# A change to a kernel

A Trainium2 kernel in raw Bass. Each change is traced through the code before it is run; then its result is given, and at the end why.

## The inputs

From the reference program:

~~~python
kernel_name = 'mk_early_fusion_embed_d1_tok_img512_r4_e080c5'
~~~

The reference program's inputs, by name, type and shape:

~~~text
x: float32 [16, 32, 32, 29]
x_txt: int32 [16, 77]
L0_tok_W: float32 [29, 128]
L0_txt_pos_table: float32 [512, 128]
L0_txt_nest_table: float32 [16, 128]
L0_txt_seg_table: float32 [8, 128]
L0_txt_W: float32 [384, 128]
L0_attn_kernel: float32 [24, 128, 64]
L0_attn_head_kernel: float32 [512, 128]
L0_ffn_ln_scale: float32 [128]
L0_ffn_ln_bias: float32 [128]
L0_ffn_shared_in_w: float32 [512, 128]
L0_ffn_shared_out_w: float32 [128, 256]
L0_ffn_shared_out_b: float32 [128]
L0_ffn_expert_in_w: float32 [512, 128]
L0_ffn_expert_out_weight: float32 [8, 128, 256]
L0_ffn_expert_out_bias: float32 [8, 128]
L0_ffn_group_gate_w: float32 [2, 128]
L0_ffn_expert_gate_w: float32 [8, 128]
L0_ffn_group_bias: float32 [2]
L0_ffn_expert_bias: float32 [8]
~~~

## The kernel

This version passes the check below. Parts that the changes do not touch are left out, as marked.

~~~python
from contextlib import ExitStack
import numpy as np
import concourse.bass as bass
from concourse import mybir
from concourse.alu_op_type import AluOpType as ALU
F32 = mybir.dt.float32
F32R = mybir.dt.float32r
I32 = mybir.dt.int32
ACT = mybir.ActivationFunctionType
AX = mybir.AxisListType
P = 128
B, HW, F = 16, 1024, 29
TXT = 77
T = HW + TXT
TP = T + 1
IMG = HW // P
NT = IMG + 1
TW = NT * P
D = 128
H, DH = 8, 64
PAIRS = H // 2
CHUNK = 368
CHUNKS = [(0, CHUNK), (CHUNK, CHUNK), (2 * CHUNK, TP - 2 * CHUNK)]
NC = len(CHUNKS)
STEPS = NC * NT
ALL = PAIRS * STEPS
GW = 3 * P
E, EG, HID = 8, 4, 256
KC = HID // P
HALF = H * DH // 2
EPS = 1e-5
NEST, SEG = 16, 8
LANES = 4
SB = 3
NP = 3
PROJ = [4 + j for j in range(NT)]
STATS, TURN, GATE, WEIGHTS = 13, 18, 22, 25
EMBED = 59
MAXROW = 23
STORE = 102
PAUSE = ("pause",)
DIV = 4
def rows(t):
    return P if t < IMG else TXT
def queries(j):
    return P if j < IMG else TP - IMG * P
LOAD = {"v": (48, 0, 36), "qk": (48, 95, 130), "max": (16, 50, 0), "maxrow": (10, 50, 0), "sum": (65, 0, 36),
        "proj": (88, 20, 0), "turn1": (30, 50, 50), "turn2": (30, 0, 50), "gate": (60, 180, 0),
        "count": (30, 0, 50), "up": (48, 60, 20), "upx": (48, 60, 36), "shared": (66, 20, 0),
        "expert": (135, 155, 0), "turnx": (20, 0, 40), "embed": (90, 70, 0)}
STEP = (130, 0, 70)
JOB = {"invert": 63, "scale": 45, "split": 50, "statistics": 90, "moments": 130, "rank": 200, "weights": 200}
EVEN_MAX, EVEN_V, EVEN_POST = (0, 1, 0), (1, 0, 0), (1, 0.5, 0)
def projections(p):
    return [("qk", p, "kq"[n % 2], n // 2) for n in range(2 * NC)]
def maxima(p):
    units, first_need, seen = [], {}, set()
    for n in range(1, 2 * NC):
        c0, cw = CHUNKS[(n - 1) // 2]
        new = [("max", p, i, j, c) for i in range(2) for j in range(NT) for c in range(n // 2 + 1)
               if j * P + queries(j) <= c0 + cw and (i, j, c) not in seen]
        seen |= {u[2:] for u in new}
        first_need[new[0]] = projections(p)[0 if n == 1 else n:n + 1]
        units += new
    return units, first_need
def load(u):
    return LOAD["upx" if u[0] == "up" and u[2:] == (1, u[3], 1) else u[0]]
def plan(attn, post, prep):
    at = [[] for _ in range(ALL)]
    used = [list(STEP) if attn else [0, 0, 0] for _ in range(ALL)]
    def job(s, name):
        used[s][1] += JOB[name]
    def put(s, u):
        at[s].append(u)
        used[s] = [a + b for a, b in zip(used[s], load(u))]
        if u[0] == "sum":
            for part in range(DIV):
                job(s + 1 + part, "invert")
            job(s + 1 + DIV, "scale")
        if load(u) == LOAD["upx"]:
            job(s + 2, "split")
    def fill(units, first, last, weights):
        def weighted(loads):
            return sum(w * x for w, x in zip(weights, loads))
        def place(level):
            s, backlog, places = first, 0, []
            for u in units:
                while s <= last and (u == PAUSE or weighted(used[s]) + backlog >= level):
                    backlog = max(0, backlog + weighted(used[s]) - level)
                    s += 1
                    if u == PAUSE:
                        break
                if s > last:
                    return None
                if u != PAUSE:
                    places.append((s, u))
                    backlog += weighted(load(u))
            return places
        level = 50
        while place(level) is None:
            level += 2
        for s, u in place(level):
            put(s, u)
    if attn:
        for q in range(PAIRS * NC - 1):
            put(NT * (q + 1) + 2, ("sum", q))
    if post:
        put(1, ("sum", PAIRS * NC - 1))
        for j in range(NT):
            put(PROJ[j], ("proj", j))
        for g in range(3):
            job(PROJ[3 * g + 2] + 1, "statistics")
            put(TURN + g, ("turn2", g))
        job(STATS, "moments")
        put(GATE, ("gate",))
        job(GATE + 1, "rank")
        job(WEIGHTS, "weights")
        put(WEIGHTS + 2, ("count",))
    if prep:
        put(EMBED, ("turnx",))
        for g in range(2):
            put(EMBED + 1 + g, ("embed", g))
        for g in range(2):
            job(EMBED + 2 + g, "statistics")
        job(EMBED + 4, "moments")
        for g in range(3):
            put(EMBED + 11 + g, ("turn1", g))
    for p in range(PAIRS):
        if (attn and p < PAIRS - 1) or (prep and p == PAIRS - 1):
            nxt = (p + 1) % PAIRS
# ... lines 131 to 139 left out
        units = []
# ... lines 141 to 147 left out
class Segment:
    def __init__(self, attn, post, prep, before):
        self.attn, self.post, self.prep = attn, post, prep
        self.ends = post
        self.at = plan(attn, post, prep)
        self.before = before
# ... lines 154 to 156 left out
        for units in self.at:
# ... lines 158 to 163 left out
    def after(self, times):
        return [b + times * u for b, u in zip(self.before, self.uses)]
    def value(self, it, u):
        k = self.bank[u]
        return it * self.uses[k] + self.before[k] + self.order[u]
def fusion_kernel(nc, x, x_txt, tok_w, pos, nest, seg, txt_w, attn_w, head_w, ln_scale, ln_bias,
                  sh_in, sh_out, sh_out_b, ex_in, ex_out, ex_out_b, group_w, expert_w,
                  group_b, expert_b, pe_table, out):
    ctx = ExitStack()
    text_dram = nc.dram_tensor("text_rows", (B, TXT, D), F32, kind="Internal").ap()
    resid_dram = nc.dram_tensor("resid_rows", (B, P, NT * D), F32, kind="Internal").ap()
    def sb(stack, name, shape, dt=F32):
        return stack.enter_context(nc.sbuf_tensor(name, shape, dt))
    def sem(name):
        return ctx.enter_context(nc.semaphore(name))
    scores = ctx.enter_context(nc.psum_tensor("scores", [P, SB, 512], F32))
    o_ps = ctx.enter_context(nc.psum_tensor("o_ps", [P, 512], F32))
    work = ctx.enter_context(nc.psum_tensor("work", [P, LANES, 512], F32))
# ... lines 182 to 187 left out
    wo = sb(ctx, "wo", [P, PAIRS, D])
# ... lines 189 to 208 left out
    with ExitStack() as tmp:
# ... lines 210 to 235 left out
        N_ZEROED = 4
        @block.gpsimd
        def _(pool):
            nc.gpsimd.memset(ident[:], 0.0).then_inc(s_pool, 1)
            pool.wait_ge(s_pool, 1)
            nc.gpsimd.affine_select(out=ident[:], in_=ident[:], compare_op=ALU.not_equal, fill=1.0,
                                    base=0, pattern=[[-1, P]], channel_multiplier=1).then_inc(s_pool, 1)
            nc.gpsimd.iota(iota_e[:], pattern=[[1, NEST]], base=0, channel_multiplier=0,
                           allow_small_or_imprecise_dtypes=True).then_inc(s_pool, 1)
        @block.sync
        def _(sp):
# ... lines 247 to 257 left out
            sp.dma_start(attn_raw[:], attn_w.rearrange("a p n -> p a n")).then_inc(raw_loaded, 16)
            sp.dma_start(wo[:], head_w.rearrange("(a p) n -> p a n", p=P)).then_inc(raw_loaded, 16)
            sp.dma_start(ln_cols[:, 0:1], ln_scale.rearrange("(p a) -> p a", a=1)).then_inc(raw_loaded, 16)
            sp.dma_start(ln_cols[:, 1:2], ln_bias.rearrange("(p a) -> p a", a=1)).then_inc(raw_loaded, 16)
# ... lines 262 to 277 left out
        NG = len(groups)
# ... lines 279 to 311 left out
        @block.scalar
        def _(act):
            act.wait_ge(raw_loaded, 16 * 28)
            v = attn_raw[:].rearrange("p (h w) n -> p w h n", w=3)
            nc.scalar.copy(wqk_hi[:, 0], v[:, 0])
            nc.scalar.copy(wqk_hi[:, 1], v[:, 1])
            nc.scalar.copy(wv_hi[:].rearrange("p (h n) -> p h n", h=H), v[:, 2]).then_inc(s_hi, 1)
            for g, group in enumerate(groups):
                act.wait_ge(s_turned, 12 + g)
                w = work[:, g % LANES, :]
                if g < 2:
                    nc.scalar.copy(up_hi[:, g].rearrange("p a n -> p (a n)"), w).then_inc(s_hi, 1)
                    continue
                for i in range(len(group)):
# ... lines 326 to 331 left out
        def _(dve):
# ... lines 333 to 338 left out
            def then(ins):
                done[0] += 1
                ins.then_inc(chain, 1)
                dve.wait_ge(chain, done[0])
            dve.wait_ge(loaded, 16)
            dve.wait_ge(zeroed, N_ZEROED)
# ... lines 345 to 384 left out
            for g in range(4):
                dve.wait_ge(s_turned, 8 + g)
                nc.vector.tensor_tensor(text_h[:, 4 * g:4 * g + 4, :],
                                        work[0:TXT, g, :].rearrange("p (a b) -> p a b", a=4),
                                        base[:].unsqueeze(1).broadcast_to((TXT, 4, D)), ALU.add).then_inc(s_taken, 1)
            for g, group in enumerate(groups):
                dve.wait_ge(s_hi, 2 + g)
                w = work[:, g % LANES, :]
                if g < 2:
                    nc.vector.tensor_tensor(up_lo[:, g].rearrange("p a n -> p (a n)"), w,
                                            up_hi[:, g].rearrange("p a n -> p (a n)"), ALU.subtract).then_inc(s_taken, 1)
                    continue
                for i in range(len(group)):
                    m = 4 * (g - 2) + i
                    e, k = m // KC, m % KC
# ... lines 400 to 407 left out
            nc.vector.tensor_tensor(wv_lo[:].rearrange("p (h n) -> p h n", h=H), v[:, 2],
                                    wv_hi[:].rearrange("p (h n) -> p h n", h=H), ALU.subtract)
    yt_hi = sb(ctx, "yt_hi", [P, TW], F32R)
    yt_lo = sb(ctx, "yt_lo", [P, TW], F32R)
    q_a = [[sb(ctx, f"q_a{r}{i}", [P, TP], F32R) for i in range(2)] for r in range(2)]
    k_a = [[sb(ctx, f"k_a{r}{i}", [P, TP], F32R) for i in range(2)] for r in range(2)]
    q_b = [[sb(ctx, f"q_b{r}{i}", [P, TP], F32R) for i in range(2)] for r in range(2)]
    k_b = [[sb(ctx, f"k_b{r}{i}", [P, TP], F32R) for i in range(2)] for r in range(2)]
    values = sb(ctx, "values", [P, NT, H * DH])
    probs = sb(ctx, "probs", [P, NP, 2, CHUNK])
    sums = sb(ctx, "sums", [P, 2, 2, CHUNK])
    heads_t = sb(ctx, "heads_t", [P, PAIRS, TW])
    part_max = sb(ctx, "part_max", [P, 2 * NT, NC])
    neg_max = sb(ctx, "neg_max", [P, 2 * NT])
    max_rows = sb(ctx, "max_rows", [2 * NT, P], F32R)
    h_in = sb(ctx, "h_in", [P, NT, D])
    h_out = sb(ctx, "h_out", [P, NT, D])
    normed = sb(ctx, "normed", [P, NT * D])
    x_t = normed[:, 0:2 * P]
    counts = sb(ctx, "counts", [P, 12, 32])
    counts_t = sb(ctx, "counts_t", [P, 3 * P])
    flat_hi = sb(ctx, "flat_hi", [P, GW], F32R)
    flat_lo = sb(ctx, "flat_lo", [P, GW], F32R)
    hid = sb(ctx, "hid", [P, 2, KC, GW])
    hid_hi = sb(ctx, "hid_hi", [P, KC, GW], F32R)
# ... lines 433 to 440 left out
    rstd = [sb(ctx, f"rstd_{n}", [P, NT]) for n in range(2)]
    shift = [sb(ctx, f"shift_{n}", [P, NT]) for n in range(2)]
    logits = sb(ctx, "logits", [P, NT, 2 + E])
    g_on = sb(ctx, "g_on", [P, 2, NT])
    e_sel = sb(ctx, "e_sel", [P, NT, EG])
    e_tmp = sb(ctx, "e_tmp", [P, NT, EG])
    e_exp = sb(ctx, "e_exp", [P, NT, EG])
    e_max = sb(ctx, "e_max", [P, NT])
    rank = sb(ctx, "rank", [P, NT, EG])
    beats = sb(ctx, "beats", [P, 3, NT, 3])
    four = sb(ctx, "four", [P, EG])
    den = sb(ctx, "den", [P, 2, NT])
    comb = sb(ctx, "comb", [P, NT, E])
    filled = [sem(f"work_filled{k}") for k in range(LANES)]
    drained = [sem(f"work_drained{k}") for k in range(LANES)]
    x_loaded = sem("x_loaded")
    seeded = sem("seeded")
    resid_stored = sem("resid_stored")
    resid_loaded = sem("resid_loaded")
    out_stored = sem("out_stored")
    max_loaded = sem("max_loaded")
    scores_ready = sem("scores_ready")
    probs_ready = sem("probs_ready")
    probs_used = sem("probs_used")
    sums_done = sem("sums_done")
    heads_out = sem("heads_out")
    heads_scaled = sem("heads_scaled")
    qk_hi = sem("qk_hi")
# ... lines 469 to 484 left out
    PREPARED = 2
# ... lines 486 to 493 left out
    epi = Segment(False, True, False, last.after(1))
    def wait(eng, s, v):
        if not isinstance(v, int) or v > 0:
            eng.wait_ge(s, v)
    def wait_filled(eng, seg, it, u):
        wait(eng, filled[seg.bank[u]], seg.value(it, u))
    def wait_drained(eng, seg, it, *units):
        for k in range(LANES):
            of_bank = [u for u in units if seg.bank[u] == k]
            if of_bank:
                wait(eng, drained[k], seg.value(it, max(of_bank, key=seg.order.get)))
    def wait_bank(eng, seg, it, u, *needed):
        wait(eng, drained[seg.bank[u]], seg.value(it, u) - 1)
        wait_drained(eng, seg, it, *[n for n in needed if seg.bank[n] != seg.bank[u]])
    def run(eng, step):
        def iteration(seg, it, b):
            for s in range(ALL):
                step(seg, it, b, s)
        iteration(pro, 0, -1)
        iteration(first, 0, 0)
        with eng.Fori(1, B - 1) as b:
            iteration(loop, b - 1, b)
        iteration(last, 0, B - 1)
        iteration(epi, 0, B)
    def cut(s):
        return s // STEPS, s % STEPS // NT, s % NT
    def summed(s):
        return (NT - 1) * (s // NT) + max(s % NT, 1)
    block = ctx.enter_context(nc.Block())
    @block.tensor
    def _(pe):
        def needs(u):
            if u in (("v", 0, 0), ("qk", 0, "k", 0)):
                return [("turn1", g) for g in range(3)]
            if u[0] == "max":
                return max_needs.get(u, [])
            if u[0] == "gate":
                return [("turn2", g) for g in range(3)]
            if u[0] == "shared":
                return [("up", u[1] // 3, 0, k, 1) for k in range(KC)] + [("count",)]
            if u[0] == "embed":
                return [("turnx",)]
            return []
        def unit(seg, it, b, u):
            k, kind = seg.bank[u], u[0]
# ... lines 539 to 553 left out
            elif kind == "max":
                _, p, i, j, c = u
                c0, cw = CHUNKS[c]
                n = queries(j)
                mm = nc.tensor.matmul(w[0:n, 0:cw], q_a[p % 2][i][:, j * P:j * P + n],
                                      k_a[p % 2][i][:, c0:c0 + cw], start=True, stop=True)
            elif kind == "maxrow":
                pe.wait_ge(max_ready, PAIRS * b + (u[1] - 1) % PAIRS + 2)
                mm = nc.tensor.transpose(w[0:2 * NT, 0:P], neg_max[:], ident[:])
            elif kind == "sum":
                q = u[1]
                bb = b - 1 if q == PAIRS * NC - 1 else b
                pe.wait_ge(sums_done, (NT - 1) * (PAIRS * NC * bb + q + 1))
                cw = CHUNKS[q % NC][1]
                for i in range(2):
                    mm = nc.tensor.matmul(w[64 * i:64 * i + 64, 0:cw], ones[:], sums[:, q % 2, i, 0:cw],
                                          start=True, stop=True)
            elif kind == "proj":
                j = u[1]
                if j == 0:
                    pe.wait_ge(heads_scaled, PAIRS * NC * b - 1)
                if (j + 1) * P > CHUNKS[-1][0] and j * P <= CHUNKS[-1][0]:
                    pe.wait_ge(heads_scaled, PAIRS * NC * b)
                for p in range(PAIRS):
                    mm = nc.tensor.matmul(w[:, 0:D], heads_t[:, p, j * P:(j + 1) * P], wo[:, p, :],
                                          start=(p == 0), stop=(p == PAIRS - 1))
            elif kind in ("turn1", "turn2"):
                g, n = u[1], int(kind == "turn2")
                item = b - 1 if n else b + 1
                pe.wait_ge(norm_ready[n], NT * item + 3 * g + 3)
                for j in range(3):
                    mm = nc.tensor.transpose(w[:, j * P:(j + 1) * P],
                                             normed[:, (3 * g + j) * P:(3 * g + j + 1) * P], ident[:])
            elif kind == "gate":
                for j in range(NT):
                    mm = nc.tensor.matmul(w[:, j * (2 + E):(j + 1) * (2 + E)], normed[:, j * P:(j + 1) * P],
                                          gate_w[:], start=True, stop=True)
            elif kind == "count":
                pe.wait_ge(counted, b)
                for g in range(3):
                    mm = nc.tensor.transpose(w[:, g * P:(g + 1) * P],
                                             counts[:, 4 * g:4 * g + 4, :].rearrange("p a n -> p (a n)"), ident[:])
            elif kind == "up":
# ... lines 597 to 618 left out
            elif kind == "turnx":
# ... lines 620 to 622 left out
                for g in range(2):
                    mm = nc.tensor.transpose(w[:, g * P:(g + 1) * P],
                                             counts[:, 4 * g:4 * g + 4, :].rearrange("p a n -> p (a n)"), ident[:])
            elif kind == "embed":
                g = u[1]
                mm = nc.tensor.matmul(w, x_t[:, g * P:(g + 1) * P], tok_blocks[:].rearrange("p a n -> p (a n)"),
                                      start=True, stop=True)
            mm.then_inc(filled[k], 1)
        def score(seg, b, s):
            p, c, t = cut(s)
            if s % STEPS == 0:
                pe.wait_ge(max_loaded, 64 * (PAIRS * b + p + 1))
            c0, cw = CHUNKS[c]
            n = rows(t)
            for i in range(2):
                h = 2 * s + i
                wait(pe, probs_ready, 2 * ALL * b + h - SB + 1)
                o = scores[0:n, h % SB, 0:cw]
                nc.tensor.matmul(o, k_a[p % 2][i][:, t * P:t * P + n], q_a[p % 2][i][:, c0:c0 + cw],
                                 start=True, stop=False)
                nc.tensor.matmul(o, k_b[p % 2][i][:, t * P:t * P + n], q_b[p % 2][i][:, c0:c0 + cw],
                                 start=False, stop=True).then_inc(scores_ready, 1)
        def weigh(seg, it, b, s):
            p, c, t = cut(s)
            pe.wait_ge(probs_ready, 2 * (ALL * b + s + 1))
            if s == 0:
                for k in range(LANES):
                    wait(pe, drained[k], it * seg.uses[k] + seg.before[k])
            if s == ALL // 2:
                wait_drained(pe, seg, it, *[("v", 1, j) for j in range(NT)])
            if t == 0:
                wait(pe, heads_out, PAIRS * NC * b + s // NT)
            cw, n = CHUNKS[c][1], rows(t)
            for i in range(2):
                h = 2 * p + i
                mm = nc.tensor.matmul(o_ps[64 * i:64 * i + 64, 0:cw], values[0:n, t, h * DH:(h + 1) * DH],
                                      probs[0:n, s % NP, i, 0:cw], start=(t == 0), stop=(t == NT - 1))
            mm.then_inc(probs_used, 1)
        def step(seg, it, b, s):
            units = seg.at[s]
            if seg.attn:
                score(seg, b, s)
            if s == 0 and seg.ends:
                weigh(seg, it, b - 1, ALL - 1)
            if seg.attn and s > 0:
                early = len(units) // 2 if s % NT else 0
                for u in units[:early]:
                    unit(seg, it, b, u)
                units = units[early:]
                weigh(seg, it, b, s - 1)
            for u in units:
                unit(seg, it, b, u)
        pe.wait_ge(prepared, PREPARED)
        run(pe, step)
    @block.scalar
    def _(act):
        def unit(seg, it, b, u):
            k, kind = seg.bank[u], u[0]
            w = work[:, k, :]
            if kind not in ("v", "qk", "sum", "turn1", "turn2", "count", "up", "turnx") or (kind == "up" and u[4]):
                return
            wait_filled(act, seg, it, u)
            if kind == "v":
                _, half, j = u
                wait(act, probs_used, ALL * b if half else ALL * b + ALL // 2)
                nc.scalar.copy(values[:, j, half * HALF:(half + 1) * HALF], w[:, 0:HALF]).then_inc(drained[k], 1)
            elif kind == "qk":
                _, p, what, c = u
                c0, cw = CHUNKS[c]
                for i in range(2):
                    src = w[64 * i:64 * i + 64, 0:cw]
                    a, z = (k_a, k_a) if what == "k" else (q_a, q_b)
                    nc.scalar.copy(a[p % 2][i][0:64, c0:c0 + cw], src)
                    o = 64 if what == "k" else 0
                    nc.scalar.copy(z[p % 2][i][o:o + 64, c0:c0 + cw], src).then_inc(qk_hi, 1)
            elif kind == "sum":
                q = u[1]
                cw = CHUNKS[q % NC][1]
                nc.scalar.copy(sums[:, q % 2, 0, 0:cw], w[:, 0:cw]).then_inc(drained[k], 1)
            elif kind == "turn1":
                g = u[1]
                nc.scalar.copy(yt_hi[:, g * GW:(g + 1) * GW], w[:, 0:GW]).then_inc(yt_hi_ready, 1)
            elif kind == "turn2":
                g = u[1]
                nc.scalar.activation(normed[:, g * GW:(g + 1) * GW], w[:, 0:GW], ACT.Identity,
                                     bias=ln_cols[:, 1:2], scale=ln_cols[:, 0:1]).then_inc(drained[k], 1)
            elif kind == "count":
                nc.scalar.copy(counts_t[:], w[:, 0:3 * P]).then_inc(drained[k], 1)
            elif kind == "turnx":
                nc.scalar.copy(x_t, w[:, 0:2 * P]).then_inc(drained[k], 1)
            elif kind == "up":
                _, c, path, k2, half = u
                nc.scalar.activation(hid[:, path, k2, :], w[:, 0:GW], ACT.Tanh, scale=0.5).then_inc(tanh_ready, 1)
        def normalise(n, item, src, g):
            act.wait_ge(shift_ready[n], item + 1)
            for j in range(3 * g, 3 * g + 3):
                nc.scalar.activation(normed[:, j * D:(j + 1) * D], src[:, j, :], ACT.Identity,
                                     bias=shift[n][:, j:j + 1], scale=rstd[n][:, j:j + 1]).then_inc(norm_ready[n], 1)
        def heads(seg, it, b, q):
            act.wait_ge(probs_used, ALL * b + NT * (q + 1))
            if q < NC and seg.post:
                wait_filled(act, seg, it, ("proj", 3 * q + 2))
            c0, cw = CHUNKS[q % NC]
            nc.scalar.copy(heads_t[:, q // NC, c0:c0 + cw], o_ps[:, 0:cw]).then_inc(heads_out, 1)
        def step(seg, it, b, s):
            if seg.attn:
                p, c, t = cut(s)
                wait(act, probs_used, ALL * b + s - NP + 1)
                if not isinstance(b, int) or b > 0 or s >= NP:
                    wait(act, sums_done, (NT - 1) * PAIRS * NC * b + summed(s - NP))
                cw, n = CHUNKS[c][1], rows(t)
                for i in range(2):
                    h = 2 * s + i
                    act.wait_ge(scores_ready, 2 * ALL * b + h + 1)
                    nc.scalar.activation(probs[0:n, s % NP, i, 0:cw], scores[0:n, h % SB, 0:cw], ACT.Exp,
                                         scale=DH ** -0.5).then_inc(probs_ready, 1)
                if t == 0 and s > 0:
                    heads(seg, it, b, s // NT - 1)
            if s == 0 and seg.ends:
                heads(seg, it, b - 1, PAIRS * NC - 1)
            if seg.post and s == GATE + 2:
                act.wait_ge(sel_ready, b)
                nc.scalar.activation(e_exp[:], e_sel[:], ACT.Exp).then_inc(sel_exp, 1)
            for u in seg.at[s]:
                unit(seg, it, b, u)
            if seg.post and TURN - 2 <= s <= TURN:
                normalise(1, b - 1, h_out, s - TURN + 2)
            if seg.prep and EMBED + 8 <= s <= EMBED + 10:
                normalise(0, b + 1, h_in, s - EMBED - 8)
            for u in seg.at[s - 1] if s > 0 else []:
                if load(u) == LOAD["upx"]:
                    wait_drained(act, seg, it, u)
                    nc.scalar.copy(hid_hi[:, u[3], :], hid[:, 1, u[3], :]).then_inc(hid_hi_ready, 1)
        act.wait_ge(prepared, PREPARED)
        run(act, step)
    @block.vector
    def _(dve):
        done = [0]
        inverted = {}
        def then(ins):
            done[0] += 1
            ins.then_inc(s_chain, 1)
            dve.wait_ge(s_chain, done[0])
        def unit(seg, it, b, u):
            k, kind = seg.bank[u], u[0]
# ... lines 768 to 794 left out
            elif kind == "maxrow":
                wait(dve, max_loaded, 64 * (PAIRS * b + (u[1] - 1) % PAIRS + 1))
                nc.vector.tensor_copy(max_rows[:], w[0:2 * NT, 0:P]).then_inc(drained[k], 1)
            elif kind == "proj":
                j = u[1]
                dve.wait_ge(resid_loaded, 16 * b)
                nc.vector.tensor_tensor(h_out[:, j, :], w[:, 0:D], h_out[:, j, :], ALU.add).then_inc(drained[k], 1)
            elif kind == "turn1":
                g = u[1]
# ... lines 804 to 806 left out
            elif kind == "gate":
                nc.vector.tensor_tensor(logits[:], w[:, 0:NT * (2 + E)].rearrange("p (a n) -> p a n", a=NT),
                                        gate_b[:].unsqueeze(1).broadcast_to((P, NT, 2 + E)),
                                        ALU.add).then_inc(drained[k], 1)
                wait_drained(dve, seg, it, u)
                choose_group()
# ... lines 813 to 825 left out
            elif kind == "shared":
                t = u[1]
                nc.vector.tensor_tensor(h_out[:, t, :], w[:, 0:D], h_out[:, t, :], ALU.add).then_inc(drained[k], 1)
            elif kind == "expert":
                _, t, g = u
                wait_drained(dve, seg, it, ("expert", t, 0) if g else ("shared", t))
                o = h_out[:, t, :]
                for e in range(EG):
# ... lines 834 to 839 left out
            elif kind == "embed":
                g = u[1]
                wait(dve, seeded, 32 * (b + 2))
                o = h_in[:, 4 * g:4 * g + 4, :].rearrange("p a n -> p (a n)")
                nc.vector.tensor_tensor(o, w, o, ALU.add).then_inc(drained[k], 1)
        def divide(seg, it, b, q, part):
            n = PAIRS * NC * (b - 1 if q == PAIRS * NC - 1 else b) + q
            c0, cw = CHUNKS[q % NC]
            inverse = sums[:, q % 2, 0, :]
            if part == 0:
                wait_drained(dve, seg, it, ("sum", q))
            if part < DIV:
                cols = slice(part * CHUNK // DIV, min((part + 1) * CHUNK // DIV, cw))
                done[0] += 1
                nc.vector.reciprocal(inverse[:, cols], inverse[:, cols]).then_inc(s_chain, 1)
                inverted[q] = done[0]
            else:
                dve.wait_ge(s_chain, inverted[q])
                dve.wait_ge(heads_out, n + 1)
                o = heads_t[:, q // NC, c0:c0 + cw]
                nc.vector.tensor_tensor(o, inverse[:, 0:cw], o, ALU.mult).then_inc(heads_scaled, 1)
        def split_flat(seg, it, c):
            wait_drained(dve, seg, it, ("turn2", c))
            src = normed[:, c * GW:(c + 1) * GW]
            then(nc.vector.tensor_copy(flat_hi[:], src))
            nc.vector.tensor_tensor(flat_lo[:], src, flat_hi[:], ALU.subtract).then_inc(flat_split, 1)
        def statistics(src, tiles):
            for j in tiles:
                ins = nc.vector.bn_stats(stats[:, j, :], src[:, j, :])
            return ins
        def moments(n):
            nc.vector.tensor_tensor(mean2[:], stats[:, :, 1], stats[:, :, 4], ALU.add)
            nc.vector.tensor_tensor(msq[:], stats[:, :, 2], stats[:, :, 5], ALU.add)
            then(nc.vector.tensor_tensor(mdiff[:], stats[:, :, 1], stats[:, :, 4], ALU.subtract))
            nc.vector.tensor_scalar(neg_mean[n][:], mean2[:], -0.5, None, ALU.mult)
            then(nc.vector.scalar_tensor_tensor(out=mdiff[:], in0=mdiff[:], scalar=0.25, in1=mdiff[:],
                                                op0=ALU.mult, op1=ALU.mult))
            ins = nc.vector.scalar_tensor_tensor(out=var[n][:], in0=msq[:], scalar=1.0 / D, in1=mdiff[:],
                                                 op0=ALU.mult, op1=ALU.add)
            then(ins)
            scale, eps = (1.0 + EPS, EPS * EPS) if n else (1.0, EPS)
            nc.vector.tensor_scalar(var[n][:], var[n][:], scale, eps, ALU.mult, ALU.add).then_inc(var_ready[n], 1)
        def choose_group():
            nc.vector.tensor_tensor(g_on[:, 0, :], logits[:, :, 0], logits[:, :, 1], ALU.is_ge)
            then(nc.vector.tensor_tensor(g_on[:, 1, :], logits[:, :, 1], logits[:, :, 0], ALU.is_gt))
            for g, o in ((0, e_tmp), (1, e_sel)):
                ins = nc.vector.tensor_tensor(o[:], logits[:, :, 2 + g * EG:2 + (g + 1) * EG],
                                              g_on[:, g, :].unsqueeze(2).broadcast_to((P, NT, EG)), ALU.mult)
            then(ins)
            then(nc.vector.tensor_tensor(e_sel[:], e_sel[:], e_tmp[:], ALU.add))
            then(nc.vector.tensor_reduce(e_max[:], e_sel[:], AX.X, ALU.max))
        def rank_experts():
            for d in (1, 2, 3):
                nc.vector.tensor_tensor(beats[:, d - 1, :, 0:EG - d], e_sel[:, :, d:], e_sel[:, :, 0:EG - d], ALU.is_gt)
            then(nc.vector.tensor_copy(rank[:], four[:].unsqueeze(1).broadcast_to((P, NT, EG))))
            nc.vector.tensor_tensor(e_sel[:], e_sel[:], e_max[:].unsqueeze(2).broadcast_to((P, NT, EG)),
                                    ALU.subtract).then_inc(sel_ready, 1)
            for d in (1, 2, 3):
                m = beats[:, d - 1, :, 0:EG - d]
                then(nc.vector.tensor_tensor(rank[:, :, 0:EG - d], rank[:, :, 0:EG - d], m, ALU.add))
                then(nc.vector.tensor_tensor(rank[:, :, d:], rank[:, :, d:], m, ALU.subtract))
            then(nc.vector.tensor_scalar(rank[:], rank[:], 1.5, None, ALU.is_lt))
# ... lines 902 to 919 left out
        def step(seg, it, b, s):
            if s == 0:
                if done[0]:
                    nc.vector.sem_clear(s_chain)
                done[0] = 0
            for u in seg.at[s - 2] if s > 1 else []:
                if load(u) == LOAD["upx"]:
                    _, c, _, k2, _ = u
                    dve.wait_ge(hid_hi_ready, 3 * KC * (b - 1) + KC * c + k2 + 1)
                    nc.vector.tensor_tensor(hid_lo[:, k2, :], hid[:, 1, k2, :], hid_hi[:, k2, :],
                                            ALU.subtract).then_inc(hid_split, 1)
            for u in seg.at[s]:
                unit(seg, it, b, u)
            for part in range(DIV + 1):
                for u in seg.at[s - 1 - part] if s > part else []:
                    if u[0] == "sum":
                        divide(seg, it, b, u[1], part)
            if seg.post:
                for g in range(3):
                    if s == PROJ[3 * g + 2] + 1:
                        wait_drained(dve, seg, it, *[("proj", j) for j in range(3 * g, 3 * g + 3)])
                        then(statistics(h_out, range(3 * g, 3 * g + 3)))
                if s == STATS:
                    moments(1)
                if s == TURN + 3:
                    split_flat(seg, it, 0)
                if s == GATE + 1:
                    rank_experts()
                if s == WEIGHTS:
                    weights(b)
            if seg.prep:
                for g in range(2):
                    if s == EMBED + 2 + g:
                        wait_drained(dve, seg, it, ("embed", g))
                        then(statistics(h_in, range(4 * g, 4 * g + 4 + g)))
                if s == EMBED + 4:
                    moments(0)
        nc.vector.sem_clear(s_chain)
        nc.vector.memset(counts[:], 0.0)
        nc.vector.memset(h_in[:, IMG, :], 0.0).then_inc(cleared, 1)
        for r in range(2):
            for i in range(2):
                then(nc.vector.memset(k_b[r][i][64:128, :].bitcast(F32), 0.0))
                nc.vector.memset(k_b[r][i][64:65, :].bitcast(F32), 1.0)
        nc.vector.memset(heads_t[:, :, TP:], 0.0)
        nc.vector.memset(part_max[:], 0.0)
        nc.vector.memset(minus_half[:], -0.5)
        nc.vector.memset(four[:, 0:1], 0.0)
        nc.vector.memset(four[:, 1:2], 1.0)
        nc.vector.memset(four[:, 2:3], 2.0)
        nc.vector.memset(four[:, 3:4], 3.0).then_inc(prepared, 1)
        dve.wait_ge(prepared, PREPARED)
        run(dve, step)
    @block.gpsimd
    def _(pool):
        def root(n, item):
            pool.wait_ge(var_ready[n], item + 1)
            nc.gpsimd.tensor_tensor(rstd[n][:], var[n][:], minus_half[:], ALU.pow).then_inc(rstd_ready[n], 1)
            pool.wait_ge(rstd_ready[n], item + 1)
            nc.gpsimd.tensor_tensor(shift[n][:], neg_mean[n][:], rstd[n][:], ALU.mult).then_inc(shift_ready[n], 1)
        def step(seg, it, b, s):
            if seg.post and s == STATS:
                root(1, b - 1)
            if seg.prep and s == EMBED + 4:
                root(0, b + 1)
            if not seg.attn:
                return
            p, c, t = cut(s)
            if t == 0:
                return
            q = s // NT
            cw, n = CHUNKS[c][1], rows(t)
            pool.wait_ge(probs_ready, 2 * (ALL * b + s + 1))
            acc = sums[0:n, q % 2, :, 0:cw]
            if t == 1:
                if not isinstance(b, int) or b > 0 or q >= 2:
                    pool.wait_ge(heads_scaled, PAIRS * NC * b + q - 1)
                nc.gpsimd.tensor_tensor(acc, probs[:, (s - 1) % NP, :, 0:cw], probs[:, s % NP, :, 0:cw],
                                        ALU.add).then_inc(sums_done, 1)
            else:
                pool.wait_ge(sums_done, (NT - 1) * (PAIRS * NC * b + q) + t - 1)
                nc.gpsimd.tensor_tensor(acc, acc, probs[0:n, s % NP, :, 0:cw], ALU.add).then_inc(sums_done, 1)
        for r in range(2):
            for i in range(2):
                ins = nc.gpsimd.memset(q_b[r][i][64:128, :].bitcast(F32), 0.0)
        ins.then_inc(prepared, 1)
        pool.wait_ge(prepared, PREPARED)
        run(pool, step)
    @block.sync
    def _(sp):
        def wait_then(sem_wait, *args):
            sem_wait(*args)
            sp.sem_inc(sp_passed, 1)
        x_rows = x.rearrange("b h w f -> b (h w) f").rearrange("b (p j) f -> b p j f", j=IMG)
        out_img = out[:, 0:HW, :].rearrange("b (p j) d -> b p j d", j=IMG)
        def seed(n):
            sp.dma_start(h_in[:, 0:IMG, :], pe_table.rearrange("(p j) d -> p j d", j=IMG)).then_inc(seeded, 16)
            sp.dma_start(h_in[0:TXT, IMG, :], text_dram[n]).then_inc(seeded, 16)
        def step(seg, it, b, s):
            if seg.post and s == 0:
                wait_then(sp.wait_ge, resid_stored, 16 * b)
                sp.dma_start(h_out[:].rearrange("p a n -> p (a n)"), resid_dram[b - 1]).then_inc(resid_loaded, 16)
            if seg.prep and s == 30:
                if seg.post:
                    wait_then(wait_drained, sp, seg, it, ("count",))
                sp.dma_start(counts[:, 0:IMG, 0:F], x_rows[b + 1]).then_inc(x_loaded, 16)
                wait_then(wait, sp, norm_ready[0], NT * (b + 1))
                seed(b + 1)
            if seg.prep and s == EMBED + 3:
                wait_then(wait_drained, sp, seg, it, ("embed", 1))
                sp.dma_start(resid_dram[b + 1], h_in[:].rearrange("p a n -> p (a n)")).then_inc(resid_stored, 16)
                wait_then(sp.wait_ge, resid_stored, 16 * (b + 2))
            for u in seg.at[s]:
                if u[0] == "maxrow":
                    wait_then(wait_drained, sp, seg, it, u)
                    for i in range(2):
                        row = q_b[u[1] % 2][i][64:65, :].bitcast(F32)
                        r = i * NT
                        sp.dma_start(row[:, 0:HW].rearrange("p (a n) -> p a n", a=IMG),
                                     max_rows[r:r + IMG, :].bitcast(F32)).then_inc(max_loaded, 16)
                        sp.dma_start(row[:, HW:TP], max_rows[r + IMG:r + NT, 0:TP - HW].bitcast(F32)).then_inc(max_loaded, 16)
            if seg.post and s == STORE:
                wait_then(wait_drained, sp, seg, it, ("expert", NT - 1, 1))
                sp.dma_start(out_img[b - 1], h_out[:, 0:IMG, :]).then_inc(out_stored, 16)
                sp.dma_start(out[b - 1, HW:T, :], h_out[0:TXT, IMG, :]).then_inc(out_stored, 16)
                wait_then(sp.wait_ge, out_stored, 32 * b)
# ... lines 1046 to 1048 left out
_INS = ['x', 'x_txt', 'L0_tok_W', 'L0_txt_pos_table', 'L0_txt_nest_table', 'L0_txt_seg_table', 'L0_txt_W',
# ... lines 1050 to 1053 left out
def position_table():
    position = np.arange(HW, dtype=np.float32)[:, None]
    div_term = np.exp(np.arange(0, D, 2, dtype=np.float32) * np.float32(-np.log(10000.0) / D))
    table = np.zeros((HW, D), dtype=np.float32)
    table[:, 0::2] = np.sin(position * div_term)
    table[:, 1::2] = np.cos(position * div_term)
    return table
def kernel(**inputs):
# ... lines 1062 to 1065 left out
    for name in _INS + ["pe_table"]:
        a = np.ascontiguousarray(inputs[name] if name in inputs else position_table())
        arrays[f"in_{name}_dram"] = a
        args.append(nc.dram_tensor(f"in_{name}_dram", a.shape, mybir.dt.from_np(a.dtype), kind="ExternalInput").ap())
    args.append(nc.dram_tensor("out_0_dram", (B, T, D), F32, kind="ExternalOutput").ap())
# ... lines 1071 to 1074 left out
~~~

## The check

Each version is built for the chip and then run in the instruction-level simulator with its race detector on. The run must end, and the outputs must be finite and agree with the reference within bounds. A version can fail by a data race, a semaphore race, a deadlock, NaN or inf, wrong values, a read of memory that it has not written, or a refusal by the build. The simulator fills memory that was never written with NaN and refuses most reads of bytes that still belong to an earlier tile.

## Change 1, to the kernel above

~~~diff
--- before.py
+++ after.py
@@ -32,7 +32,8 @@
 NEST, SEG = 16, 8
 LANES = 4
 SB = 3
-NP = 3
+NP = 5
+GROUP = 3
 PROJ = [4 + j for j in range(NT)]
 STATS, TURN, GATE, WEIGHTS = 13, 18, 22, 25
 EMBED = 59
@@ -48,7 +49,8 @@
         "proj": (88, 20, 0), "turn1": (30, 50, 50), "turn2": (30, 0, 50), "gate": (60, 180, 0),
         "count": (30, 0, 50), "up": (48, 60, 20), "upx": (48, 60, 36), "shared": (66, 20, 0),
         "expert": (135, 155, 0), "turnx": (20, 0, 40), "embed": (90, 70, 0)}
-STEP = (130, 0, 70)
+SCORE = (66, 0, 70)
+WEIGH = (240, 0, 0)
 JOB = {"invert": 63, "scale": 45, "split": 50, "statistics": 90, "moments": 130, "rank": 200, "weights": 200}
 EVEN_MAX, EVEN_V, EVEN_POST = (0, 1, 0), (1, 0, 0), (1, 0.5, 0)
 def projections(p):
@@ -67,7 +69,10 @@
     return LOAD["upx" if u[0] == "up" and u[2:] == (1, u[3], 1) else u[0]]
 def plan(attn, post, prep):
     at = [[] for _ in range(ALL)]
-    used = [list(STEP) if attn else [0, 0, 0] for _ in range(ALL)]
+    used = [list(SCORE) if attn else [0, 0, 0] for _ in range(ALL)]
+    for s in range(0, ALL, GROUP):
+        if attn:
+            used[s] = [a + w for a, w in zip(used[s], WEIGH)]
     def job(s, name):
         used[s][1] += JOB[name]
     def put(s, u):
@@ -103,7 +108,7 @@
             put(s, u)
     if attn:
         for q in range(PAIRS * NC - 1):
-            put(NT * (q + 1) + 2, ("sum", q))
+            put(NT * (q + 1) + 3, ("sum", q))
     if post:
         put(1, ("sum", PAIRS * NC - 1))
         for j in range(NT):
@@ -416,11 +421,11 @@
     values = sb(ctx, "values", [P, NT, H * DH])
     probs = sb(ctx, "probs", [P, NP, 2, CHUNK])
     sums = sb(ctx, "sums", [P, 2, 2, CHUNK])
-    heads_t = sb(ctx, "heads_t", [P, PAIRS, TW])
+    heads_t = sb(ctx, "heads_t", [P, (PAIRS - 1) * TP + TW])
     part_max = sb(ctx, "part_max", [P, 2 * NT, NC])
     neg_max = sb(ctx, "neg_max", [P, 2 * NT])
     max_rows = sb(ctx, "max_rows", [2 * NT, P], F32R)
-    h_in = sb(ctx, "h_in", [P, NT, D])
+    h_in = heads_t[:, (PAIRS - 1) * TP:].rearrange("p (a n) -> p a n", a=NT)
     h_out = sb(ctx, "h_out", [P, NT, D])
     normed = sb(ctx, "normed", [P, NT * D])
     x_t = normed[:, 0:2 * P]
@@ -447,7 +452,7 @@
     e_exp = sb(ctx, "e_exp", [P, NT, EG])
     e_max = sb(ctx, "e_max", [P, NT])
     rank = sb(ctx, "rank", [P, NT, EG])
-    beats = sb(ctx, "beats", [P, 3, NT, 3])
+    beats = logits[:].rearrange("p a n -> p (a n)")[:, 0:9 * NT].rearrange("p (d a n) -> p d a n", d=3, a=NT)
     four = sb(ctx, "four", [P, EG])
     den = sb(ctx, "den", [P, 2, NT])
     comb = sb(ctx, "comb", [P, NT, E])
@@ -517,6 +522,10 @@
         iteration(epi, 0, B)
     def cut(s):
         return s // STEPS, s % STEPS // NT, s % NT
+    def slot(s):
+        return s // GROUP % 2 * 2 + s % GROUP if s % GROUP < GROUP - 1 else NP - 1
+    def held(s):
+        return GROUP if s % GROUP == GROUP - 1 else 2 * GROUP
     def summed(s):
         return (NT - 1) * (s // NT) + max(s % NT, 1)
     block = ctx.enter_context(nc.Block())
@@ -575,7 +584,7 @@
                 if (j + 1) * P > CHUNKS[-1][0] and j * P <= CHUNKS[-1][0]:
                     pe.wait_ge(heads_scaled, PAIRS * NC * b)
                 for p in range(PAIRS):
-                    mm = nc.tensor.matmul(w[:, 0:D], heads_t[:, p, j * P:(j + 1) * P], wo[:, p, :],
+                    mm = nc.tensor.matmul(w[:, 0:D], heads_t[:, p * TP + j * P:p * TP + (j + 1) * P], wo[:, p, :],
                                           start=(p == 0), stop=(p == PAIRS - 1))
             elif kind in ("turn1", "turn2"):
                 g, n = u[1], int(kind == "turn2")
@@ -642,7 +651,7 @@
                                  start=True, stop=False)
                 nc.tensor.matmul(o, k_b[p % 2][i][:, t * P:t * P + n], q_b[p % 2][i][:, c0:c0 + cw],
                                  start=False, stop=True).then_inc(scores_ready, 1)
-        def weigh(seg, it, b, s):
+        def weigh_one(seg, it, b, s):
             p, c, t = cut(s)
             pe.wait_ge(probs_ready, 2 * (ALL * b + s + 1))
             if s == 0:
@@ -656,20 +665,23 @@
             for i in range(2):
                 h = 2 * p + i
                 mm = nc.tensor.matmul(o_ps[64 * i:64 * i + 64, 0:cw], values[0:n, t, h * DH:(h + 1) * DH],
-                                      probs[0:n, s % NP, i, 0:cw], start=(t == 0), stop=(t == NT - 1))
+                                      probs[0:n, slot(s), i, 0:cw], start=(t == 0), stop=(t == NT - 1))
             mm.then_inc(probs_used, 1)
+        def weigh(seg, it, b, s):
+            for done in range(s - GROUP, s):
+                weigh_one(seg, it, b, done)
         def step(seg, it, b, s):
             units = seg.at[s]
             if seg.attn:
                 score(seg, b, s)
             if s == 0 and seg.ends:
-                weigh(seg, it, b - 1, ALL - 1)
-            if seg.attn and s > 0:
-                early = len(units) // 2 if s % NT else 0
+                weigh(seg, it, b - 1, ALL)
+            if seg.attn and s > 0 and s % GROUP == 0:
+                early = len(units) // 2
                 for u in units[:early]:
                     unit(seg, it, b, u)
                 units = units[early:]
-                weigh(seg, it, b, s - 1)
+                weigh(seg, it, b, s)
             for u in units:
                 unit(seg, it, b, u)
         pe.wait_ge(prepared, PREPARED)
@@ -722,23 +734,26 @@
             act.wait_ge(probs_used, ALL * b + NT * (q + 1))
             if q < NC and seg.post:
                 wait_filled(act, seg, it, ("proj", 3 * q + 2))
+            if q == (PAIRS - 1) * NC and seg.prep:
+                act.wait_ge(resid_stored, 16 * (b + 2))
             c0, cw = CHUNKS[q % NC]
-            nc.scalar.copy(heads_t[:, q // NC, c0:c0 + cw], o_ps[:, 0:cw]).then_inc(heads_out, 1)
+            nc.scalar.copy(heads_t[:, q // NC * TP + c0:q // NC * TP + c0 + cw], o_ps[:, 0:cw]).then_inc(heads_out, 1)
         def step(seg, it, b, s):
             if seg.attn:
                 p, c, t = cut(s)
-                wait(act, probs_used, ALL * b + s - NP + 1)
-                if not isinstance(b, int) or b > 0 or s >= NP:
-                    wait(act, sums_done, (NT - 1) * PAIRS * NC * b + summed(s - NP))
+                back = held(s)
+                wait(act, probs_used, ALL * b + s - back + 1)
+                if not isinstance(b, int) or b > 0 or s >= back:
+                    wait(act, sums_done, (NT - 1) * PAIRS * NC * b + summed(s - back))
                 cw, n = CHUNKS[c][1], rows(t)
                 for i in range(2):
                     h = 2 * s + i
                     act.wait_ge(scores_ready, 2 * ALL * b + h + 1)
-                    nc.scalar.activation(probs[0:n, s % NP, i, 0:cw], scores[0:n, h % SB, 0:cw], ACT.Exp,
+                    nc.scalar.activation(probs[0:n, slot(s), i, 0:cw], scores[0:n, h % SB, 0:cw], ACT.Exp,
                                          scale=DH ** -0.5).then_inc(probs_ready, 1)
-                if t == 0 and s > 0:
+                if t == 1 and s > 1:
                     heads(seg, it, b, s // NT - 1)
-            if s == 0 and seg.ends:
+            if s == 1 and seg.ends:
                 heads(seg, it, b - 1, PAIRS * NC - 1)
             if seg.post and s == GATE + 2:
                 act.wait_ge(sel_ready, b)
@@ -856,7 +871,7 @@
             else:
                 dve.wait_ge(s_chain, inverted[q])
                 dve.wait_ge(heads_out, n + 1)
-                o = heads_t[:, q // NC, c0:c0 + cw]
+                o = heads_t[:, q // NC * TP + c0:q // NC * TP + c0 + cw]
                 nc.vector.tensor_tensor(o, inverse[:, 0:cw], o, ALU.mult).then_inc(heads_scaled, 1)
         def split_flat(seg, it, c):
             wait_drained(dve, seg, it, ("turn2", c))
@@ -961,7 +976,6 @@
             for i in range(2):
                 then(nc.vector.memset(k_b[r][i][64:128, :].bitcast(F32), 0.0))
                 nc.vector.memset(k_b[r][i][64:65, :].bitcast(F32), 1.0)
-        nc.vector.memset(heads_t[:, :, TP:], 0.0)
         nc.vector.memset(part_max[:], 0.0)
         nc.vector.memset(minus_half[:], -0.5)
         nc.vector.memset(four[:, 0:1], 0.0)
@@ -994,11 +1008,11 @@
             if t == 1:
                 if not isinstance(b, int) or b > 0 or q >= 2:
                     pool.wait_ge(heads_scaled, PAIRS * NC * b + q - 1)
-                nc.gpsimd.tensor_tensor(acc, probs[:, (s - 1) % NP, :, 0:cw], probs[:, s % NP, :, 0:cw],
+                nc.gpsimd.tensor_tensor(acc, probs[:, slot(s - 1), :, 0:cw], probs[:, slot(s), :, 0:cw],
                                         ALU.add).then_inc(sums_done, 1)
             else:
                 pool.wait_ge(sums_done, (NT - 1) * (PAIRS * NC * b + q) + t - 1)
-                nc.gpsimd.tensor_tensor(acc, acc, probs[0:n, s % NP, :, 0:cw], ALU.add).then_inc(sums_done, 1)
+                nc.gpsimd.tensor_tensor(acc, acc, probs[0:n, slot(s), :, 0:cw], ALU.add).then_inc(sums_done, 1)
         for r in range(2):
             for i in range(2):
                 ins = nc.gpsimd.memset(q_b[r][i][64:128, :].bitcast(F32), 0.0)
@@ -1024,10 +1038,12 @@
                     wait_then(wait_drained, sp, seg, it, ("count",))
                 sp.dma_start(counts[:, 0:IMG, 0:F], x_rows[b + 1]).then_inc(x_loaded, 16)
                 wait_then(wait, sp, norm_ready[0], NT * (b + 1))
+                if seg.post:
+                    wait_then(wait_drained, sp, seg, it, ("proj", NT - 1))
                 seed(b + 1)
             if seg.prep and s == EMBED + 3:
                 wait_then(wait_drained, sp, seg, it, ("embed", 1))
-                sp.dma_start(resid_dram[b + 1], h_in[:].rearrange("p a n -> p (a n)")).then_inc(resid_stored, 16)
+                sp.dma_start(resid_dram[b + 1], h_in.rearrange("p a n -> p (a n)")).then_inc(resid_stored, 16)
                 wait_then(sp.wait_ge, resid_stored, 16 * (b + 2))
             for u in seg.at[s]:
                 if u[0] == "maxrow":
~~~

### Trace

1. Hunks in order.
- `NP = 5`, `GROUP = 3`: the ring `probs` goes from 3 slots to 5.
- `SCORE`, `WEIGH` replace `STEP` in `plan`: loads only, which move units between steps.
- `put(NT * (q + 1) + 3, ("sum", q))`: each sum unit placed here is one step later.
- `heads_t` becomes flat, 3·1102+1152 = 4458 columns, and `h_in` becomes its last 1152.
- `beats` becomes a view of `logits`.
- `slot`, `held`: new index into `probs`, and its reuse distance.
- `proj` reads at stride TP; `weigh` handles three steps at each multiple of 3.
- `heads`: a `resid_stored` wait for q = 9, new columns, issued at t == 1 or s == 1.
- ACT's step uses `held`; `divide` uses flat columns; the memset of heads_t's tail goes; Pool uses `slot`.
- SP waits for the last `proj` to drain before `seed`.

2. Slots. ALL = 108. Steps 0,1,2 take slots 0,1,4; steps 3,4,5 take 2,3,4; step 6 takes 0 again. So reuse distance is 6 for s%3 in {0,1} and 3 for s%3 == 2, exactly `held`. 108/3 = 36 groups is even, so parity carries across items: step 0 of the next item takes slot 0, last used by step 102. Slots are right.

3. Is each overwrite ordered after its readers? ACT step 5 waits `probs_used` ≥ 5-3+1 = 3, the weighing of step 2, and `sums_done` ≥ `summed(2)` = 2. Step 6 waits for 1 and `summed(0)` = 1, which is the t == 1 add that reads step 0. Step 0 of item b waits 108b-5 and `summed(-6)` = -8+3 = -5, so 96b-5: step 102 is t = 3 of q = 11, and 96(b-1)+88+3 = 96b-5. Both agree. For b == 0 the guard `s >= back` skips the early trips.

4. Can grouped weighing deadlock? PE at step 3 issues score 3, whose waits are `probs_ready` 4 and 5; ACT steps 0..2 need no weighing. Then it weighs 0,1,2, needing `probs_ready` 6. In general ACT steps s-1, s, s+1 around a multiple of 3 need counts s-3, s-5, s-4, all supplied at PE step s-3; step s+2 needs s, supplied at step s. Last trip: steps 105..107 are weighed at next step 0 by `weigh(seg, it, b - 1, ALL)`, and ACT step 2 then needs 108b. The epilogue has `ends` true, so the last item is weighed too.

5. Early units now run before the weighing also at s%9 == 0. Do they need that weighing? A `v` half-0 drain needs 108b+54, supplied at step 54. The matmul of `v` itself does not wait for it; PE would stick if, before that weighing, an early unit reused a lane held by such a `v`. Within one step, four lanes make that take about five early units. The placement lines are partly left out, but no printed line forms such a cycle. At step 0 the weighing still precedes all units. Half-1 values are awaited inside `weigh_one(54)`, now at step 57, which is later than before and so looser.

6. `o_ps` handover. Steps 6,7,8 are weighed at PE step 9; ACT's `heads(0)` at step 10 waits `probs_used` 9. PE step 12 begins step 9 with t == 0 and waits `heads_out` ≥ 1. ACT step 10 also needs score 10, already issued. `heads(0)` waits for `proj` 2, placed at step 6; q = 1 (s = 19) for `proj` 5 at step 9; q = 2 (s = 28) for `proj` 8 at step 12. q = 11 runs at s == 1, before PE step 3 wants `heads_out` 12b. No cycle.

7. Sum chain. q's sum is at 9(q+1)+3, its scaling at 9(q+1)+8. Pool first needs it at q+2's t == 1, step 9(q+1)+10. For q = 10: sum 102, scale 107, inside 108. q = 11: sum 1, scale 6; Pool at s = 10 needs `heads_scaled` 12b, `proj` 5 at step 9 needs 12b. PE waits at step 9 for a DVE action of step 6, whose inputs precede it. Closed.

8. Flat `heads_t`: `proj` 8 reads p·1102+1024..p·1102+1151, so 50 columns of pair p+1. Who writes those next? Pair 1's columns are written by `heads(3)` at s = 37, after `heads(2)` on ACT's strict FIFO queue, which waited for `proj` 8 filled. Their scaling is done: `proj` 5 waited `heads_scaled` 12b. The extra columns feed only output rows 78..127, and the store takes 0:TXT of the last tile.

9. For p = 3 the 50 columns are `h_in[:, 8, 78:128]`. Is that ever unwritten, now that the tail memset is gone? `nc.vector.memset(h_in[:, IMG, :], 0.0)` remains and `seed` writes rows 0..76. Finite.

10. Aliased `h_in` against pair 3. Heads q = 9 is at s = 91. It waits `resid_stored` 16(b+2), the store of item b+1, which follows `embed` drained. Statistics precede `normalise` through `var_ready`, `rstd_ready`, `shift_ready`; ACT's own reads at 67..69 are followed by `turn1` waiting `norm_ready` and ACT waiting that unit filled. In the other direction `seed(b+1)` at s == 30 waits for `("proj", NT - 1)` drained, hence all PE reads and earlier scalings. In `first` there is no `post`, but pair 3 holds no heads yet; in `last` nothing more is prepared.

11. Rows 77..127 of `h_in` tile 8 were zero and now keep old head values in columns 0..77. Does that reach an output? Those tokens are normalised to finite values. Keys use `rows(8)` = 77, and stored rows stop at 77. The key at column 1101 lies in the last `max` chunk; whether the reduction takes it is left out. If it does, the same shift applies to a whole query's softmax and cancels, short of underflow, and a normalised row keeps it of ordinary size.

12. `beats` on `logits`: 81 of 90 columns. `choose_group` ends its logits reads under `then` before `rank_experts` writes beats; the next gate write follows all `then`s on rank. The body of `weights` is left out; no printed line reads logits after that.

13. Operands and space. Slices stay step-1 F32 with partitions in dim 0; offsets p·4408 bytes are element aligned. Per partition: probs +5888, heads_t -600, h_in -4608, beats -324, net +356 bytes. The total cannot be formed.

14. No printed line yields a fault. The riskiest access is `seed` into memory that `proj` reads as pair 3, closed by the new drained wait on `("proj", NT - 1)`, with `resid_stored` closing the reverse. Remaining doubt is the left-out planning, `weights`, and 356 bytes. A pass is the forecast.

Verdict before the run: it passes the check (chance of passing: 87 in 100).

### Result

The version passed the check. It also gave the right result on a Trainium2 chip.

## Why change 1 passed

A near version failed with a data race:

~~~text
RaceCondition: Single-core race (core 0)
WRITE(probs) without proper synchronization with prior op READ(probs) which is PE instruction #1207, but this WRITE is only synchronized with PE instructions through #1204.
Prior Instruction I-2286 :  PE Matmult wait:S[probs_ready]>=R[PE_tmp_2283] out=[dt.float32@o_ps_set:[[512, 64], [1, 366]]] in=[dt.float32@probs_set:[[3680, 128], [1, 366]], dt.float32@values_set+3456:[[4608, 128], [1, 64]]] start_tensor_calc=False stop_tensor_calc=False tile_size=(128, 64) tile_position=(0, 0) 
[cut]
~~~

From that version to this one:

~~~diff
--- before.py
+++ after.py
@@ -523,4 +523,8 @@
     def cut(s):
         return s // STEPS, s % STEPS // NT, s % NT
+    def slot(s):
+        return s // GROUP % 2 * 2 + s % GROUP if s % GROUP < GROUP - 1 else NP - 1
+    def held(s):
+        return GROUP if s % GROUP == GROUP - 1 else 2 * GROUP
     def summed(s):
         return (NT - 1) * (s // NT) + max(s % NT, 1)
@@ -662,5 +666,5 @@
                 h = 2 * p + i
                 mm = nc.tensor.matmul(o_ps[64 * i:64 * i + 64, 0:cw], values[0:n, t, h * DH:(h + 1) * DH],
-                                      probs[0:n, s % NP, i, 0:cw], start=(t == 0), stop=(t == NT - 1))
+                                      probs[0:n, slot(s), i, 0:cw], start=(t == 0), stop=(t == NT - 1))
             mm.then_inc(probs_used, 1)
         def weigh(seg, it, b, s):
@@ -738,12 +742,13 @@
             if seg.attn:
                 p, c, t = cut(s)
-                wait(act, probs_used, ALL * b + s - NP + 1)
-                if not isinstance(b, int) or b > 0 or s >= NP:
-                    wait(act, sums_done, (NT - 1) * PAIRS * NC * b + summed(s - NP))
+                back = held(s)
+                wait(act, probs_used, ALL * b + s - back + 1)
+                if not isinstance(b, int) or b > 0 or s >= back:
+                    wait(act, sums_done, (NT - 1) * PAIRS * NC * b + summed(s - back))
                 cw, n = CHUNKS[c][1], rows(t)
                 for i in range(2):
                     h = 2 * s + i
                     act.wait_ge(scores_ready, 2 * ALL * b + h + 1)
-                    nc.scalar.activation(probs[0:n, s % NP, i, 0:cw], scores[0:n, h % SB, 0:cw], ACT.Exp,
+                    nc.scalar.activation(probs[0:n, slot(s), i, 0:cw], scores[0:n, h % SB, 0:cw], ACT.Exp,
                                          scale=DH ** -0.5).then_inc(probs_ready, 1)
                 if t == 1 and s > 1:
@@ -1004,9 +1009,9 @@
                 if not isinstance(b, int) or b > 0 or q >= 2:
                     pool.wait_ge(heads_scaled, PAIRS * NC * b + q - 1)
-                nc.gpsimd.tensor_tensor(acc, probs[:, (s - 1) % NP, :, 0:cw], probs[:, s % NP, :, 0:cw],
+                nc.gpsimd.tensor_tensor(acc, probs[:, slot(s - 1), :, 0:cw], probs[:, slot(s), :, 0:cw],
                                         ALU.add).then_inc(sums_done, 1)
             else:
                 pool.wait_ge(sums_done, (NT - 1) * (PAIRS * NC * b + q) + t - 1)
-                nc.gpsimd.tensor_tensor(acc, acc, probs[0:n, s % NP, :, 0:cw], ALU.add).then_inc(sums_done, 1)
+                nc.gpsimd.tensor_tensor(acc, acc, probs[0:n, slot(s), :, 0:cw], ALU.add).then_inc(sums_done, 1)
         for r in range(2):
             for i in range(2):
~~~

The `probs` ring is most exposed where one item's steps give way to the next. The new code keeps it right with `slot`. Each group of three takes slots 0,1,4 or 2,3,4, and ALL = 108 makes 36 groups, an even number. Step 0 of an item therefore reuses the slot of step 102, exactly `held(0)` = 6 steps back, and `wait(act, probs_used, ALL * b + s - back + 1)` asks for 108b-5, which covers it.

The near version indexed with `s % NP` and waited for a distance of NP = 5. But 108 % 5 = 3, so step 0 of the next item takes slot 0, last read by step 105, three steps back. Its wait, 108b-4, covers weighing only through step 103.

The message fits step 105. Offset 0 in `probs_set` is slot 0 and head 0 of the pair; width 366 is chunk 2; `values_set+3456` is 6·512 + 6·64, so t = 6, h = 6, p = 3. The writer is not printed; it is likely the Exp of step 0 in the next item. How the numbers #1204 and #1207 count was not worked out.

The rule comes from code and message: a slot's overwrite must be ordered after that slot's last read by each engine that reads it, here PE and Pool, also across the wrap.

The trace in hindsight. Step 2 decided it: "36 groups is even, so parity carries across items" is the property the near version lacked. Step 3 matched the waits to it, 108b-5 and 96b-5. 

Step 5 rested on left-out placement ("about five early units" is a guess), step 11 on the unseen reduction, step 12 on the unseen body of `weights`, and step 13 left the space total open. The pass settles these for the build and this run: no deadlock, no refusal, no wrong values. The chip result was also right.

Step 14 named `seed` into the `h_in` alias as riskiest; no run shown tests that line's removal. The near run shows the ring wrap as a demonstrated break.

To carry over. When a ring buffer's depth changes in a loop over items, check whether the slot index carries across the item boundary, here 108 steps, and that each overwrite's wait distance is no longer than the true reuse distance there.
